# A change to a kernel

A Trainium2 kernel in Tile for eight cores. Each change is traced through the code before it is run; then its result is given, and at the end why.

## The inputs

From the reference program:

~~~python
kernel_name = 'mk_prb_d1_jaxref_r4_a5697a'
_drawn_inputs = setup_float32
def setup_float32(seed: int=0):
    np.random.seed(seed)
    _w = jnp.asarray
    def _L0_attn_setup():
        import jax, jax.numpy as jnp
        import numpy as np
        DIM = 256
        B, N = (8, 1024)
        EPS = 1e-06
        key = jax.random.key(0)
        k1, k2, k3, k4 = jax.random.split(key, 4)
        x = jax.random.normal(k1, (B, N, DIM), dtype=jnp.float32)
        s = 1.0 / np.sqrt(DIM)
        W_qkv = jax.random.uniform(k2, (3 * DIM, DIM), jnp.float32, -s, s)
        W_out = jax.random.uniform(k3, (DIM, DIM), jnp.float32, -s, s)
        b_out = jax.random.uniform(k4, (DIM,), jnp.float32, -s, s)
        return {'x': x, 'W_qkv': W_qkv, 'W_out': W_out, 'b_out': b_out}
    _L0_attn_in = _L0_attn_setup()
    def _L0_ffn_setup():
        import jax, jax.numpy as jnp
        import numpy as np
        B, T, C = (2, 128, 256)
        I = 1024
        E = 8
        K = 2
        key = jax.random.key(0)
        ks = jax.random.split(key, 8)
        s = 0.02
        return {'x': jax.random.normal(ks[0], (B, T, C), jnp.float32), 'Wr1': jax.random.normal(ks[1], (C, C // 4), jnp.float32) * s, 'br1': jnp.zeros((C // 4,), jnp.float32), 'Wr2': jax.random.normal(ks[2], (C // 4, E), jnp.float32) * s, 'br2': jnp.zeros((E,), jnp.float32), 'Ws1': jax.random.normal(ks[3], (C, I), jnp.float32) * s, 'bs1': jnp.zeros((I,), jnp.float32), 'Ws2': jax.random.normal(ks[4], (I, C), jnp.float32) * s, 'bs2': jnp.zeros((C,), jnp.float32), 'We1': jax.random.normal(ks[5], (E, C, I), jnp.float32) * s, 'be1': jnp.zeros((E, I), jnp.float32), 'We2': jax.random.normal(ks[6], (E, I, C), jnp.float32) * s, 'be2': jnp.zeros((E, C), jnp.float32)}
    _L0_ffn_in = _L0_ffn_setup()
    _d = {'L0_attn_x': _L0_attn_in['x'], 'L0_attn_W_qkv': _L0_attn_in['W_qkv'], 'L0_attn_W_out': _L0_attn_in['W_out'], 'L0_attn_b_out': _L0_attn_in['b_out'], 'L0_ffn_Wr1': _L0_ffn_in['Wr1'], 'L0_ffn_br1': _L0_ffn_in['br1'], 'L0_ffn_Wr2': _L0_ffn_in['Wr2'], 'L0_ffn_br2': _L0_ffn_in['br2'], 'L0_ffn_Ws1': _L0_ffn_in['Ws1'], 'L0_ffn_bs1': _L0_ffn_in['bs1'], 'L0_ffn_Ws2': _L0_ffn_in['Ws2'], 'L0_ffn_bs2': _L0_ffn_in['bs2'], 'L0_ffn_We1': _L0_ffn_in['We1'], 'L0_ffn_be1': _L0_ffn_in['be1'], 'L0_ffn_We2': _L0_ffn_in['We2'], 'L0_ffn_be2': _L0_ffn_in['be2']}
    _x0 = _d['L0_attn_x']
    _d['L0_attn_x'] = jax.random.normal(jax.random.fold_in(jax.random.key(0), 1), (8, 512, 256), dtype=_x0.dtype)
    del _x0
    return _d
def setup_float32(seed=0):
    import zlib
    import numpy as np
    out = dict(_drawn_inputs(seed))
    spreads = {'L0_ffn_br1': (0.0, 0.1),
     'L0_ffn_br2': (0.0, 0.1),
     'L0_ffn_bs1': (0.0, 0.1),
     'L0_ffn_bs2': (0.0, 0.1),
     'L0_ffn_be1': (0.0, 0.35),
     'L0_ffn_be2': (0.0, 0.1)}
    factors = {'L0_attn_W_qkv': 3.697, 'L0_attn_W_out': 3.624}
    for name, (base, spread) in spreads.items():
        noise = np.random.default_rng([zlib.crc32(name.encode()), seed]).standard_normal(out[name].shape)
        drawn = base * np.exp(spread * noise) if base else spread * noise
        out[name] = jnp.asarray(drawn.astype(out[name].dtype))
    for name, factor in factors.items():
        out[name] = (out[name] * factor).astype(out[name].dtype)
    return out
def setup_inputs():
    return {k: jnp.asarray(v).astype(jnp.bfloat16) for k, v in setup_float32(0).items()}
~~~

## The kernel

This version passes the check below.

~~~python
import concourse.bass as bass
from concourse import mybir
from concourse.libnrt import CoreAddress, get_dma_mask_from_physical, logical_to_physical_core_id
from concourse.masks import make_identity, make_upper_triangular
BF = mybir.dt.bfloat16
F32 = mybir.dt.float32
I32 = mybir.dt.int32
ALU = mybir.AluOpType
ACTF = mybir.ActivationFunctionType
AX = mybir.AxisListType
ET = mybir.EngineType
GROUPS = [list(range(8))]
E = 8
C2, POOL0, TS, NT = 118, 128, 32, 8
PLACES = (1, 2, 2, 1, 1, 1)
STARTS = [TS * sum(PLACES[:i]) for i in range(len(PLACES))]
SLOTS = POOL0 + TS * NT
MID = SLOTS // 2
FAR = 9000.0
def input_shard_spec():
    return {"L0_attn_x": (("core_a", "core_b", "hbm"), None, None)}
def kernel(tc, ins, outs):
    nc = tc.nc
    x = ins["L0_attn_x"]
    out = outs[0]
    mm = nc.tensor.matmul
    tr = nc.tensor.transpose
    V = nc.vector
    with (
        tc.manual_schedule(engines={ET.PE, ET.Activation, ET.DVE, ET.Pool}),
        tc.sbuf_pool(name="const", bufs=1) as cp,
        tc.sbuf_pool(name="work", bufs=4) as wp,
        tc.psum_pool(name="ph", bufs=3) as ph,
        tc.psum_pool(name="pa", bufs=1) as pa,
        tc.psum_pool(name="py", bufs=2) as py,
    ):
        xs = cp.tile([128, 4, 256], BF, name="xs")
        xv = x[0].rearrange("(t p) c -> p t c", p=128)
        nc.sync.dma_start(xs[:, 0, :], xv[:, 0, :])
        nc.scalar.dma_start(xs[:, 1, :], xv[:, 1, :])
        nc.sync.dma_start(xs[:, 2:4, :], xv[:, 2:4, :])
        wr1 = cp.tile([128, 2, 64], BF, name="wr1")
        nc.sync.dma_start(wr1[:], ins["L0_ffn_Wr1"].rearrange("(k p) j -> p k j", p=128))
        ws1 = cp.tile([128, 2, 1024], BF, name="ws1")
        nc.sync.dma_start(ws1[:], ins["L0_ffn_Ws1"].rearrange("(k p) i -> p k i", p=128))
        br1 = cp.tile([64, 1], BF, name="br1")
        nc.sync.dma_start(br1[:], ins["L0_ffn_br1"][:].unsqueeze(1))
        wr2 = cp.tile([65, 8], BF, name="wr2")
        nc.sync.dma_start(wr2[0:64, :], ins["L0_ffn_Wr2"][:, :])
        nc.sync.dma_start(wr2[64:65, :], ins["L0_ffn_br2"][:].unsqueeze(0))
        bs1 = cp.tile([128, 8], BF, name="bs1")
        nc.sync.dma_start(bs1[:], ins["L0_ffn_bs1"].rearrange("(p b) -> p b", b=8))
        wv = cp.tile([128, 2, 256], BF, name="wv")
        nc.sync.dma_start(wv[:], ins["L0_attn_W_qkv"][512:768, :].rearrange("(t p) c -> p t c", p=128))
        woT = cp.tile([128, 2, 256], BF, name="woT")
        nc.sync.dma_start_transpose(woT[:], ins["L0_attn_W_out"][:, :])
        ws2 = cp.tile([128, 8, 256], BF, name="ws2")
        nc.sync.dma_start(ws2[:], ins["L0_ffn_Ws2"].rearrange("(p b) c -> p b c", b=8))
        wqT = cp.tile([128, 2, 512], BF, name="wqT")
        nc.sync.dma_start_transpose(wqT[:], ins["L0_attn_W_qkv"][0:512, :])
        be1 = cp.tile([128, 8, 8], BF, name="be1")
        nc.sync.dma_start(be1[:], ins["L0_ffn_be1"].rearrange("e (p b) -> p e b", b=8))
        nc.scalar.preload_act_table(ACTF.Sqrt)
        warm = cp.tile([128, 512], BF, name="warm")
        V.memset(warm[:], 0.0)
        ident = cp.tile([128, 128], BF, name="ident")
        make_identity(nc, ident[:])
        utri = cp.tile([128, 128], BF, name="utri")
        make_upper_triangular(nc, utri[:], val=1.0, diag=False)
        iota8 = cp.tile([128, 8], F32, name="iota8")
        nc.gpsimd.iota(iota8[:], pattern=[[1, 8]], base=0, channel_multiplier=0, allow_small_or_imprecise_dtypes=True)
        riota = cp.tile([128, 8], F32, name="riota")
        nc.gpsimd.iota(riota[:], pattern=[[-1, 8]], base=7, channel_multiplier=0, allow_small_or_imprecise_dtypes=True)
        iota = cp.tile([128, SLOTS], BF, name="iota")
        nc.gpsimd.iota(iota[:], pattern=[[1, SLOTS]], base=1 - MID, channel_multiplier=0, allow_small_or_imprecise_dtypes=True)
        eps = cp.tile([128, 1], F32, name="eps")
        V.memset(eps[:], 1e-5)
        onesq = cp.tile([128, 128], BF, name="onesq")
        V.memset(onesq[:], 1.0)
        r1T = cp.tile([65, 512], BF, name="r1T")
        dsel = cp.tile([128, 4, SLOTS], BF, name="dsel")
        dgat = cp.tile([128, 4, SLOTS], BF, name="dgat")
        h2 = cp.tile([128, 8, 128], BF, name="h2")
        bsel = cp.tile([10, 128], BF, name="bsel")
        subv = cp.tile([128, 8], F32, name="subv")
        flov = cp.tile([128, 8], F32, name="flov")
        basev = cp.tile([128, 8], F32, name="basev")
        posv = cp.tile([128, 8], F32, name="posv")
        starts = cp.tile([128, 6], F32, name="starts")
        sizes = cp.tile([128, 6], F32, name="sizes")
        for c, (tile_, vals) in enumerate((
            (subv, [1e6, 1e6, float(C2), 0, 0, 0, 0, 0]),
            (flov, [0, 0, 0.5, 0, 0, 0, 0, 0]),
            (basev, [FAR + 1000.0, FAR + 1000.0, 0] + [float(C2)] * 5),
            (posv, [0] * 8),
            (starts, [float(v) for v in STARTS]),
            (sizes, [float(TS * v) for v in PLACES]),
        )):
            nc.gpsimd.memset(tile_[:], vals[-1])
            for i, v in enumerate(vals):
                if v != vals[-1]:
                    nc.gpsimd.memset(tile_[:, i : i + 1], v)
        b2 = cp.tile([10, 256], BF, name="b2")
        wvo = cp.tile([128, 2, 256], BF, name="wvo")
        xT = cp.tile([128, 2, 512], BF, name="xT")
        wup = py.tile([128, 2, 512], F32, name="wup", tag="y")
        for i in range(8):
            mm(wup[:, i % 2, :], warm[:, 0:128], warm[:], start=True, stop=True)
        xn = cp.tile([128, 4, 256], BF, name="xn")
        st = cp.tile([128, 4, 6], F32, name="st")
        mv = cp.tile([128, 4, 2], F32, name="mv")
        rstd = cp.tile([128, 4], F32, name="rstd")
        def stats(t):
            V.bn_stats(st[:, t, :], xs[:, t, :])
        def aggr(h):
            for t in (2 * h, 2 * h + 1):
                V.bn_aggr(mv[:, t, :], st[:, t, :])
            hv = slice(2 * h, 2 * h + 2)
            nc.scalar.activation(rstd[:, hv], mv[:, hv, 1], ACTF.Sqrt, bias=eps[:])
        def norm(h):
            hv = slice(2 * h, 2 * h + 2)
            V.reciprocal(rstd[:, hv], rstd[:, hv])
            for t in (2 * h, 2 * h + 1):
                V.tensor_scalar(xn[:, t, :], xs[:, t, :], mv[:, t, 0:1], rstd[:, t : t + 1], ALU.subtract, ALU.mult)
        def x_T(j, a, b):
            for t in range(a, b):
                for k in range(2):
                    tr(xtp[j][:, k, (t - a) * 128 : (t - a + 1) * 128], xn[:, t, k * 128 : (k + 1) * 128], ident[:])
        xtp = [ph.tile([128, 2, 128], BF, name=f"xtp{j}", tag="h") for j in range(2)]
        xtp.append(py.tile([128, 2, 256], BF, name="xtp2", tag="y"))
        stats(0)
        stats(1)
        aggr(0)
        stats(2)
        norm(0)
        x_T(0, 0, 1)
        nc.scalar.copy(xT[:, :, 0:128], xtp[0][:])
        x_T(1, 1, 2)
        stats(3)
        aggr(1)
        nc.scalar.preload_act_table(ACTF.Silu)
        V.tensor_copy(xT[:, :, 128:256], xtp[1][:])
        norm(1)
        nc.gpsimd.memset(r1T[64:65, :], 1.0)
        perm = cp.tile([1, 9], I32, name="perm")
        nc.gpsimd.memset(perm[:], 0)
        nc.gpsimd.dma_start(b2[0:8, :], ins["L0_ffn_be2"][:, :])
        nc.gpsimd.dma_start(b2[8:9, :], ins["L0_ffn_bs2"][:].unsqueeze(0))
        nc.gpsimd.dma_start(b2[9:10, :], ins["L0_attn_b_out"][:].unsqueeze(0))
        class Dense:
            def __init__(self, wa, wb, bias, last=True, rank=None):
                self.bias, self.last, self.hts, self.hps, self.yp = bias, last, {}, {}, None
                if rank is None:
                    self.w1 = lambda k, i: wa[:, k, i::8]
                    self.w2 = lambda i: wb[:, i, :]
                else:
                    self.w1 = lambda k, i: wa[:, bass.ds(rank, 1), k, i::8].squeeze(1)
                    self.w2 = lambda i: wb[:, bass.ds(rank, 1), i, :].squeeze(1)
            def fc1(self, i):
                hp = ph.tile([128, 512], F32, name="hp", tag="h")
                for k in range(2):
                    mm(hp[:], self.w1(k, i), xT[:, k, :], start=k == 0, stop=k == 1)
                self.act(i, hp[:])
            def fc1_part(self, i, a, b, hp=None):
                if a == 0:
                    self.hps[i] = ph.tile([128, 512], F32, name="hp", tag="h")[:] if hp is None else hp
                for k in range(2):
                    mm(self.hps[i][:, a:b], self.w1(k, i), xT[:, k, a:b], start=(a == 0 and k == 0), stop=k == 1, skip_group_check=True)
            def act(self, i, hp):
                h = wp.tile([128, 512], BF, name="h")
                nc.scalar.activation(h[:], hp, ACTF.Silu, bias=self.bias(i))
                self.hts[i] = h
            def fc2(self, i):
                if self.yp is None:
                    self.yp = py.tile([128, 4, 256], F32, name="yp", tag="y")
                for t in range(4):
                    mm(self.yp[:, t, :], self.hts[i][:, t * 128 : (t + 1) * 128], self.w2(i),
                       start=(i == 0 and t % 2 == 0), stop=(i == 7 and self.last), skip_group_check=True)
            def steps(self):
                out = []
                for i in range(10):
                    if i < 8:
                        out.append(lambda i=i: self.fc1(i))
                    if i >= 2:
                        out.append(lambda i=i: self.fc2(i - 2))
                return out
        acc = cp.tile([128, 4, 256], F32, name="acc")
        ob = cp.tile([128, 4, 256], BF, name="ob")
        sh = Dense(ws1, ws2, lambda i: bs1[:, i : i + 1])
        S = [lambda f=f, i=i: f(i) for f, i in (
            (sh.fc1, 4), (sh.fc1, 5), (sh.fc2, 0), (sh.fc2, 1), (sh.fc1, 6), (sh.fc2, 2), (sh.fc1, 7), (sh.fc2, 3),
            (sh.fc2, 4), (sh.fc2, 5), (sh.fc2, 6), (sh.fc2, 7))]
        pr = ph.tile([64, 512], F32, name="pr", tag="h")
        def router(a, b):
            for k in range(2):
                mm(pr[:, a:b], wr1[:, k, :], xT[:, k, a:b], start=(a == 0 and k == 0), stop=k == 1, skip_group_check=True)
        early = py.tile([128, 2, 512], F32, name="early", tag="y")
        def parts(blocks, a, b):
            for i in blocks:
                sh.fc1_part(i, a, b, early[:, i % 2, :] if i > 1 else None)
        router(0, 128)
        parts(range(4), 0, 128)
        router(128, 256)
        parts(range(2), 128, 256)
        x_T(2, 2, 4)
        parts(range(2, 4), 128, 256)
        V.tensor_copy(xT[:, :, 256:512], xtp[2][:])
        pw = pa.tile([128, 2, 256], F32, name="pw", tag="pl")
        for m in range(2):
            for k in range(2):
                mm(pw[:, m, :], wv[:, k, m * 128 : (m + 1) * 128], woT[:, k, :], start=k == 0, stop=k == 1)
        router(256, 512)
        V.memset(bsel[:], 0.0)
        V.tensor_copy(bsel[:, C2:POOL0], ident[0:10, 0:10])
        V.memset(h2[:, :, C2:POOL0], 0.0)
        V.tensor_scalar(r1T[0:64, :], pr[:], br1[:], 0.0, ALU.add, ALU.max)
        V.tensor_copy(wvo[:], pw[:])
        parts(range(4), 256, 512)
        for i in range(4):
            sh.act(i, sh.hps[i])
        pl = ph.tile([128, 4, 8], F32, name="pl", tag="h")
        for t in range(4):
            mm(pl[:, t, :], r1T[:, t * 128 : (t + 1) * 128], wr2[:], start=True, stop=True)
        lg = cp.tile([128, 4, 8], F32, name="lg")
        V.tensor_copy(lg[:], pl[:])
        mx = cp.tile([128, 4, 8], F32, name="mx")
        mi = cp.tile([128, 4, 8], mybir.dt.uint32, name="mi")
        for t in range(4):
            V.max(mx[:, t, :], lg[:, t, :])
        for t in range(4):
            V.max_index(mi[:, t, :], mx[:, t, :], lg[:, t, :])
        sm = cp.tile([128, 4, 8], F32, name="sm")
        V.tensor_tensor(sm[:], mx[:], mx[:, :, 0:1].to_broadcast([128, 4, 8]), ALU.subtract)
        mif = cp.tile([128, 4, 2], F32, name="mif")
        V.tensor_copy(mif[:], mi[:, :, 0:2])
        th = cp.tile([128, 4, 8], F32, name="th")
        nc.scalar.activation(th[:], sm[:], ACTF.Tanh, scale=0.5)
        sel = cp.tile([128, 2, 4, 8], F32, name="sel")
        iota8b = iota8[:].unsqueeze(1).to_broadcast([128, 4, 8])
        for j in range(2):
            V.tensor_tensor(sel[:, j], iota8b, mif[:, :, j : j + 1].to_broadcast([128, 4, 8]), ALU.is_equal)
        mb = cp.tile([128, 4, 8], BF, name="mb")
        V.tensor_tensor(mb[:], sel[:, 0], sel[:, 1], ALU.add)
        dn = cp.tile([128, 4, 8], F32, name="dn")
        V.tensor_scalar(dn[:], th[:], -1.0, 1.0, ALU.mult, ALU.add)
        V.reciprocal(dn[:], dn[:])
        for j in range(4):
            S[j]()
        pp = pa.tile([128, 5, 8], F32, name="pp", tag="pl")
        mm(pp[:, 0:4, :], utri[:], mb[:], start=True, stop=False, skip_group_check=True)
        for t in range(4):
            mm(pp[:, t + 1 : 5, :], onesq[:], mb[:, t : t + 1, :].to_broadcast([128, 4 - t, 8]), start=False, stop=t == 3, skip_group_check=True)
        S[4]()
        S[5]()
        S[6]()
        cnt = cp.tile([128, 5, 8], F32, name="cnt")
        V.tensor_copy(cnt[:], pp[:])
        ex = cp.tile([128, 4, 8], F32, name="ex")
        V.scalar_tensor_tensor(ex[:], th[:], 1.0, dn[:], ALU.add, ALU.mult)
        key = cp.tile([128, 8], F32, name="key")
        V.scalar_tensor_tensor(key[:], cnt[:, 4, :], 8.0, riota[:], ALU.mult, ALU.add)
        sme = cp.tile([128, 4], F32, name="sme")
        V.tensor_reduce(sme[:], ex[:], AX.X, ALU.add)
        cmp_ = cp.tile([128, 8, 8], F32, name="cmp_")
        V.tensor_tensor(cmp_[:], key[:].unsqueeze(1).to_broadcast([128, 8, 8]), key[:].unsqueeze(2).to_broadcast([128, 8, 8]), ALU.is_gt)
        V.reciprocal(sme[:], sme[:])
        rank = cp.tile([128, 8], F32, name="rank")
        V.tensor_reduce(rank[:], cmp_[:], AX.X, ALU.add)
        gd = cp.tile([128, 4], F32, name="gd")
        V.tensor_tensor(gd[:], ex[:, :, 0], ex[:, :, 1], ALU.subtract)
        R = cp.tile([128, 8, 8], F32, name="R")
        V.tensor_tensor(R[:], rank[:].unsqueeze(1).to_broadcast([128, 8, 8]), iota8[:].unsqueeze(2).to_broadcast([128, 8, 8]), ALU.is_equal)
        V.tensor_tensor(gd[:], gd[:], sme[:], ALU.mult)
        pe_ = cp.tile([1, 8, 8], F32, name="pe_")
        V.tensor_tensor(pe_[:], R[0:1], iota8[0:1].unsqueeze(1).to_broadcast([1, 8, 8]), ALU.mult)
        S[7]()
        S[8]()
        tp = cp.tile([128, 4], F32, name="tp")
        nc.scalar.activation(tp[:], gd[:], ACTF.Tanh, scale=0.25)
        nR = cp.tile([128, 8, 8], F32, name="nR")
        V.tensor_tensor(nR[:], R[:], cnt[:, 4, :].unsqueeze(1).to_broadcast([128, 8, 8]), ALU.mult)
        with nc.allow_low_precision(reason="small integers"):
            V.tensor_reduce(perm[:, 0:8], pe_[:], AX.X, ALU.add)
        _, er = nc.values_load_multi_w_load_instructions(
            perm[:, 0:3], engines=(ET.SP,), min_val=0, max_val=7,
            skip_runtime_bounds_check_because="a permutation of 0..7 built from compares")
        w1 = [cp.tile([128, 2, 1024], BF, name=f"w1_{r}") for r in range(9)]
        w2 = [cp.tile([128, 8, 256], BF, name=f"w2_{r}") for r in range(9)]
        def load(j, e, parts=(1, 2)):
            if 1 in parts:
                nc.sync.dma_start(w1[j][:], ins["L0_ffn_We1"][bass.ds(e, 1), :, :].rearrange("o (k p) i -> p (o k) i", p=128))
            if 2 in parts:
                nc.sync.dma_start(w2[j][:], ins["L0_ffn_We2"][bass.ds(e, 1), :, :].rearrange("o (p b) c -> p (o b) c", b=8))
        for r in (0, 2, 1):
            load(r, er[r])
        b1x = cp.tile([128, 8, 8, 8], F32, name="b1x")
        for r in range(E):
            nc.gpsimd.tensor_tensor(b1x[:, r], be1[:].rearrange("p e b -> p b e"), R[:, r, :].unsqueeze(1).to_broadcast([128, 8, 8]), ALU.mult)
        b1R = cp.tile([128, 8, 8], F32, name="b1R")
        nS = cp.tile([128, 8], F32, name="nS")
        V.tensor_reduce(nS[:], nR[:], AX.X, ALU.add)
        S[9]()
        exc = cp.tile([128, 8], F32, name="exc")
        V.tensor_tensor(exc[:], nS[:], subv[:], ALU.subtract)
        p12 = cp.tile([128, 2, 4], F32, name="p12")
        V.tensor_tensor(exc[:], exc[:], flov[:], ALU.max)
        V.tensor_scalar(p12[:, 0], tp[:], 0.5, 0.5, ALU.mult, ALU.add)
        V.tensor_scalar(p12[:, 1], tp[:], -0.5, 0.5, ALU.mult, ALU.add)
        dpos = cp.tile([128, 5, 6], F32, name="dpos")
        V.tensor_tensor(dpos[:], starts[:].unsqueeze(1).to_broadcast([128, 5, 6]), exc[:, 2:7].unsqueeze(2).to_broadcast([128, 5, 6]), ALU.subtract)
        step = cp.tile([128, 5, 6], F32, name="step")
        def place(r):
            V.scalar_tensor_tensor(step[:, r - 2], dpos[:, r - 2], posv[:, r : r + 1], sizes[:], ALU.is_lt, ALU.mult,
                                   accum_out=posv[:, r + 1 : r + 2])
        wj = cp.tile([128, 2, 4, 8], F32, name="wj")
        w = cp.tile([128, 4, 8], F32, name="w")
        place(2)
        for j in range(2):
            V.tensor_tensor(wj[:, j], sel[:, j], p12[:, j].unsqueeze(2).to_broadcast([128, 4, 8]), ALU.mult)
        place(3)
        V.tensor_tensor(w[:], wj[:, 0], wj[:, 1], ALU.add)
        place(4)
        S[10]()
        S[11]()
        sc = cp.tile([128, 2, 4], F32, name="sc")
        qT = cp.tile([128, 2, 512], BF, name="qT")
        kk = cp.tile([128, 4, 256], BF, name="kk")
        for h in range(2):
            pq = ph.tile([128, 2, 256], F32, name="pq", tag="h")
            for t in range(2):
                for k in range(2):
                    mm(pq[:, t, :], xT[:, k, (2 * h + t) * 128 : (2 * h + t + 1) * 128], wqT[:, k, 256:512], start=k == 0, stop=k == 1)
            V.tensor_scalar(kk[:, 2 * h : 2 * h + 2, :], pq[:], 0.0, 1e-6, ALU.max, ALU.add)
        for m in range(2):
            pq = ph.tile([128, 512], F32, name="pq", tag="h")
            for k in range(2):
                mm(pq[:], wqT[:, k, m * 128 : (m + 1) * 128], xT[:, k, :], start=k == 0, stop=k == 1)
            V.tensor_scalar(qT[:, m, :], pq[:], 0.0, 1e-6, ALU.max, ALU.add)
        V.tensor_reduce(b1R[:], b1x[:], AX.X, ALU.add)
        xk = cp.tile([128, 2, 256], BF, name="xk")
        pk = ph.tile([128, 2, 256], F32, name="pk", tag="h")
        for m in range(2):
            for t in range(4):
                mm(pk[:, m, :], xn[:, t, m * 128 : (m + 1) * 128], kk[:, t, :], start=t == 0, stop=t == 3)
        nc.scalar.copy(xk[:], pk[:])
        ks = cp.tile([128, 2], BF, name="ks")
        pks = pa.tile([128, 2], F32, name="pks", tag="pl")
        for m in range(2):
            for t in range(4):
                mm(pks[:, m : m + 1], kk[:, t, m * 128 : (m + 1) * 128], onesq[:, 0:1], start=t == 0, stop=t == 3)
        V.tensor_copy(ks[:], pks[:])
        def shared(t):
            V.tensor_tensor(acc[:, t, :], sh.yp[:, t, :], xs[:, t, :], ALU.add)
        offb = cp.tile([128, 8], F32, name="offb")
        tt = cp.tile([1, 5, 5], F32, name="tt")
        y8 = cp.tile([128, 8, 8], F32, name="y8")
        rt = cp.tile([1, 5], F32, name="rt")
        offE = cp.tile([128, 8], F32, name="offE")
        oh = cp.tile([1, 5, 6], F32, name="oh")
        sE = cp.tile([128, 4, 8], F32, name="sE")
        sx = cp.tile([128, 2, 32], F32, name="sx")
        pexp = cp.tile([1, 5], I32, name="pexp")
        s0 = cp.tile([128, 8], F32, name="s0")
        bump = cp.tile([128, 8], F32, name="bump")
        ovr = cp.tile([1, 8], F32, name="ovr")
        some = cp.tile([1, 8], F32, name="some")
        place(5)
        shared(0)
        place(6)
        V.tensor_scalar(some[:], exc[0:1, :], 0.0, None, ALU.is_gt)
        V.tensor_tensor(tt[:], posv[0:1, 3:8].unsqueeze(1).to_broadcast([1, 5, 5]), starts[0:1, 1:6].unsqueeze(2).to_broadcast([1, 5, 5]), ALU.is_le)
        V.tensor_tensor(offb[:], posv[:], basev[:], ALU.add)
        V.tensor_reduce(rt[:], tt[:], AX.X, ALU.add)
        V.tensor_tensor(y8[:], R[:].rearrange("p r e -> p e r"), offb[:].unsqueeze(1).to_broadcast([128, 8, 8]), ALU.mult)
        V.tensor_tensor(oh[:], rt[:].unsqueeze(2).to_broadcast([1, 5, 6]), iota8[0:1, 0:6].unsqueeze(1).to_broadcast([1, 5, 6]), ALU.is_equal)
        V.tensor_reduce(offE[:], y8[:], AX.X, ALU.add)
        V.tensor_tensor(oh[:], oh[:], perm[:, 2:8].unsqueeze(1).to_broadcast([1, 5, 6]), ALU.mult)
        shared(1)
        with nc.allow_low_precision(reason="small integers"):
            V.tensor_reduce(pexp[:], oh[:], AX.X, ALU.add)
        V.tensor_tensor(sE[:], cnt[:, 0:4, :], offE[:].unsqueeze(1).to_broadcast([128, 4, 8]), ALU.add)
        shared(2)
        V.tensor_tensor(sx[:], sel[:].rearrange("p j t e -> p j (t e)"),
                        sE[:].rearrange("p t e -> p (t e)").unsqueeze(1).to_broadcast([128, 2, 32]), ALU.mult)
        shared(3)
        _, et = nc.values_load_multi_w_load_instructions(
            pexp[:], engines=(ET.SP,), min_val=0, max_val=7, skip_runtime_bounds_check_because="an expert, from compares")
        b1s = cp.tile([128, NT // 4, 1024], BF, name="b1s")
        owner = [j for j, n in enumerate(PLACES) for _ in range(n)]
        for j in range(len(PLACES)):
            e = er[2] if j == 0 else et[j - 1]
            for n in range(NT):
                if owner[n] == j:
                    nc.sync.dma_start(b1s[TS * (n % 4) : TS * (n % 4 + 1), n // 4, :],
                                      ins["L0_ffn_be1"][bass.ds(e, 1), :].to_broadcast([TS, 1024]))
            if j:
                load(2 + j, e, (1,))
        for j in range(1, len(PLACES)):
            load(2 + j, et[j - 1], (2,))
        dj = cp.tile([128, 2, 4, SLOTS], BF, name="dj")
        def dispatch():
            for t in range(4):
                for j in range(2):
                    V.tensor_scalar(dj[:, j, t, :], iota[:], sc[:, j, t : t + 1], p12[:, j, t : t + 1], ALU.is_equal, ALU.mult)
            V.tensor_tensor(dgat[:], dj[:, 0], dj[:, 1], ALU.add)
            V.tensor_scalar(dsel[:], dgat[:], 0.0, None, ALU.is_gt)
            V.tensor_copy(dgat[:, :, C2 : C2 + 8], w[:])
            V.memset(dgat[:, :, C2 + 8 : POOL0], 1.0)
        wov = cp.tile([128, 4, 6], F32, name="wov")
        def overflow_flag():
            lim = cp.tile([1, 2, 8], F32, name="lim")
            V.tensor_tensor(lim[:, 0], riota[0:1, :], ovr[:], ALU.mult)
            V.scalar_tensor_tensor(lim[:, 1], iota8[0:1, :], -1.0, ovr[:], ALU.add, ALU.mult)
            flag = cp.tile([1, 2], I32, name="flag")
            with nc.allow_low_precision(reason="small integers"):
                V.tensor_reduce(flag[:], lim[:], AX.X, ALU.max)
            V.tensor_scalar(flag[:, 0:1], flag[:, 0:1], -1, 5, ALU.mult, ALU.add)
            return flag
        def overflow_gates():
            gov = cp.tile([128, 2, 4], F32, name="gov")
            V.tensor_scalar(gov[:], sc[:], SLOTS - MID + 0.5, None, ALU.is_gt)
            V.scalar_tensor_tensor(gov[:], sc[:], FAR + 900.0 - MID, gov[:], ALU.is_lt, ALU.mult)
            V.tensor_tensor(gov[:], gov[:], p12[:], ALU.mult)
            for j in range(2):
                V.tensor_tensor(wj[:, j], sel[:, j], gov[:, j].unsqueeze(2).to_broadcast([128, 4, 8]), ALU.mult)
            wo_ = cp.tile([128, 4, 8], F32, name="wo_")
            V.tensor_tensor(wo_[:], wj[:, 0], wj[:, 1], ALU.add)
            wox = cp.tile([128, 4, 6, 8], F32, name="wox")
            for t in range(4):
                V.tensor_tensor(wox[:, t], R[:, 2:8, :], wo_[:, t, :].unsqueeze(1).to_broadcast([128, 6, 8]), ALU.mult)
            V.tensor_reduce(wov[:].rearrange("p t r -> p (t r)"), wox[:].rearrange("p t r e -> p (t r) e"), AX.X, ALU.add)
        D0 = Dense(w1[0], w2[0], lambda i: b1R[:, 0, i : i + 1])
        S = D0.steps()
        S[0]()
        S[1]()
        mo = cp.tile([128, 2, 256], BF, name="mo")
        pk = ph.tile([128, 2, 256], F32, name="pk", tag="h")
        for m in range(2):
            for k in range(2):
                mm(pk[:, m, :], xk[:, k, m * 128 : (m + 1) * 128], wvo[:, k, :], start=k == 0, stop=k == 1)
        nc.scalar.copy(mo[:], pk[:])
        pd = pa.tile([128, 4], F32, name="pd", tag="pl")
        for t in range(4):
            for k in range(2):
                mm(pd[:, t : t + 1], qT[:, k, t * 128 : (t + 1) * 128], ks[:, k : k + 1], start=k == 0, stop=k == 1)
        z = cp.tile([128, 4], F32, name="z")
        V.tensor_scalar(z[:], pd[:], 1e-6, None, ALU.add)
        wR = cp.tile([128, 4, 2], F32, name="wR")
        wx = cp.tile([128, 4, 2, 8], F32, name="wx")
        V.tensor_reduce(s0[:], sx[:].rearrange("p j (t e) -> p (j t) e", e=8), AX.X, ALU.add)
        V.tensor_tensor(ovr[:], offb[0:1, :], nS[0:1, :], ALU.add)
        V.tensor_scalar(bump[:], s0[:], C2 - 0.5, float(POOL0 - C2), ALU.is_gt, ALU.mult)
        V.scalar_tensor_tensor(ovr[:], ovr[:], SLOTS - POOL0 + C2 + 0.5, some[:], ALU.is_gt, ALU.mult)
        V.reciprocal(z[:], z[:])
        V.scalar_tensor_tensor(sc[:].rearrange("p j t -> p (j t)"), s0[:], 1.0 - MID, bump[:], ALU.add, ALU.add)
        S[2]()
        S[3]()
        S[4]()
        patt = py.tile([128, 4, 256], F32, name="patt", tag="y")
        for t in range(4):
            for k in range(2):
                mm(patt[:, t, :], qT[:, k, t * 128 : (t + 1) * 128], mo[:, k, :], start=k == 0, stop=k == 1)
        dispatch()
        for t in range(4):
            V.tensor_tensor(wx[:, t], R[:, 0:2, :], w[:, t, :].unsqueeze(1).to_broadcast([128, 2, 8]), ALU.mult)
        V.tensor_reduce(wR[:].rearrange("p t r -> p (t r)"), wx[:].rearrange("p t r e -> p (t r) e"), AX.X, ALU.add)
        for t in range(4):
            V.scalar_tensor_tensor(acc[:, t, :], patt[:, t, :], z[:, t : t + 1], acc[:, t, :], ALU.mult, ALU.add)
        for j in range(5, 11):
            S[j]()
        xg = cp.tile([128, 2, SLOTS], BF, name="xg")
        def gather(m):
            gp = ph.tile([128, SLOTS], F32, name="gp", tag="h")
            for t in range(4):
                mm(gp[:], xn[:, t, m * 128 : (m + 1) * 128], dsel[:, t, :], start=t == 0, stop=t == 3)
            V.tensor_copy(xg[:, m, :], gp[:])
        gT = cp.tile([128, SLOTS // 128, 512], BF, name="gT")
        def gates_T(c0, c1):
            gps = ph.tile([128, c1 - c0, 512], BF, name="gps", tag="h")
            for c in range(c0, c1):
                for t in range(4):
                    tr(gps[:, c - c0, t * 128 : (t + 1) * 128], dgat[:, t, c * 128 : (c + 1) * 128], ident[:])
            V.tensor_copy(gT[:, c0:c1, :], gps[:])
        ys = cp.tile([128, SLOTS // 128, 256], BF, name="ys")
        hbs = {}
        def r2_fc1(g):
            hp = ph.tile([128, 4, 128], F32, name="hp", tag="h")
            for i in range(4):
                for k in range(2):
                    mm(hp[:, i, :], w1[2][:, k, 4 * g + i :: 8], xg[:, k, 0:POOL0], start=k == 0, stop=k == 1)
            hb = wp.tile([128, 4, 128], F32, name="hb", tag="hb")
            V.tensor_tensor(hb[:], hp[:], b1R[:, 2, 4 * g : 4 * g + 4].unsqueeze(2).to_broadcast([128, 4, 128]), ALU.add)
            hbs[g] = hb
        def r2_act(g):
            nc.scalar.activation(h2[:, 4 * g : 4 * g + 4, 0:C2], hbs[g][:, :, 0:C2], ACTF.Silu)
        def r2_fc2():
            y = pa.tile([128, 256], F32, name="y2", tag="pl")
            mm(y[:], bsel[:], b2[:], start=True, stop=False)
            for i in range(8):
                mm(y[:], h2[:, i, :], w2[2][:, i, :], start=False, stop=i == 7)
            V.tensor_copy(ys[:, 0, :], y[:])
        hq = cp.tile([128, NT // 4, 1024], BF, name="hq")
        h4 = cp.tile([128, NT // 4, 8, 128], BF, name="h4")
        def sm_fc1(b, g):
            hp = ph.tile([128, 512], F32, name="hp", tag="h")
            for k in range(2):
                for n in range(4):
                    o = n * TS
                    mm(hp[o : o + TS, :], xg[:, k, POOL0 + b * 128 + o : POOL0 + b * 128 + o + TS],
                       w1[2 + owner[4 * b + n]][:, k, g * 512 : (g + 1) * 512],
                       start=k == 0, stop=k == 1, tile_position=(0, o), skip_group_check=True)
            hb = wp.tile([128, 512], F32, name="hb", tag="hb")
            V.tensor_tensor(hb[:], hp[:], b1s[:, b, g * 512 : (g + 1) * 512], ALU.add)
            hbs[b, g] = hb
        def sm_act(b, g):
            nc.scalar.activation(hq[:, b, g * 512 : (g + 1) * 512], hbs[b, g][:], ACTF.Silu)
        def sm_T(b):
            pt = ph.tile([128, 8, 128], BF, name="ptq", tag="h")
            for i in range(8):
                tr(pt[:, i, :], hq[:, b, i::8], ident[:])
            V.tensor_copy(h4[:, b], pt[:])
        def sm_fc2(b):
            y = (ph if b else pa).tile([128, 256], F32, name="y4", tag="h" if b else "pl")
            for i in range(8):
                for n in range(4):
                    o = n * TS
                    mm(y[o : o + TS, :], h4[:, b, i, o : o + TS], w2[2 + owner[4 * b + n]][:, i, :],
                       start=i == 0, stop=i == 7, tile_position=(0, o), skip_group_check=True)
            V.tensor_copy(ys[:, 1 + b, :], y[:])
        yl = {}
        hh = cp.tile([128, 2, 8, 256], BF, name="hh")
        def r1_fc1(h, i):
            hp = ph.tile([128, 256], F32, name="hp", tag="h")
            for k in range(2):
                mm(hp[:], w1[1][:, k, i::8], xT[:, k, h * 256 : (h + 1) * 256], start=k == 0, stop=k == 1)
            nc.scalar.activation(hh[:, h, i, :], hp[:], ACTF.Silu, bias=b1R[:, 1, i : i + 1])
        def r1_fc1q(q, i):
            hp = ph.tile([128, 128], F32, name="hp", tag="h")
            for k in range(2):
                mm(hp[:], w1[1][:, k, i::8], xT[:, k, q * 128 : (q + 1) * 128], start=k == 0, stop=k == 1)
            nc.scalar.activation(hh[:, 1, i, (q - 2) * 128 : (q - 1) * 128], hp[:], ACTF.Silu, bias=b1R[:, 1, i : i + 1])
        def r1_fc2(t, i):
            if i == 0:
                yl[t] = (pa if t == 2 else py).tile([128, 256], F32, name="yl", tag="pl" if t == 2 else "y")
            mm(yl[t][:], hh[:, t // 2, i, (t % 2) * 128 : (t % 2 + 1) * 128], w2[1][:, i, :], start=i == 0, stop=i == 7)
        def final(t):
            V.scalar_tensor_tensor(ob[:, t, :], yl[t][:], wR[:, t, 1:2], acc[:, t, :], ALU.mult, ALU.add)
        def into_acc(t, psum, gate):
            V.scalar_tensor_tensor(acc[:, t, :], psum, wR[:, t, gate : gate + 1], acc[:, t, :], ALU.mult, ALU.add)
        S[11]()
        gather(0)
        S[12]()
        gather(1)
        S[13]()
        gates_T(0, 2)
        r2_fc1(0)
        S[14]()
        r2_fc1(1)
        S[15]()
        gates_T(2, 3)
        r2_act(0)
        r2_act(1)
        for t in range(3):
            into_acc(t, D0.yp[:, t, :], 0)
        r1_fc1(0, 0)
        r1_fc1(0, 1)
        r2_fc2()
        into_acc(3, D0.yp[:, 3, :], 0)
        r1_fc1(0, 2)
        sm_fc1(0, 0)
        sm_fc1(0, 1)
        r1_fc1(0, 3)
        sm_act(0, 0)
        sm_act(0, 1)
        for i in range(3):
            r1_fc2(0, i)
        sm_fc1(1, 0)
        sm_fc1(1, 1)
        flag = overflow_flag()
        r1_fc1(0, 4)
        sm_act(1, 0)
        sm_act(1, 1)
        for i in range(2):
            r1_fc2(1, i)
        sm_T(0)
        r1_fc1(0, 5)
        r1_fc2(1, 2)
        r1_fc2(0, 3)
        r1_fc2(1, 3)
        r1_fc1(0, 6)
        r1_fc2(0, 4)
        r1_fc2(1, 4)
        sm_T(1)
        lo, hi = (
            nc.values_load(flag[:, j : j + 1], engines=(ET.PE, ET.Activation, ET.DVE, ET.Pool, ET.SP), min_val=0, max_val=5 + j,
                           skip_runtime_bounds_check_because="ranks from compares of 0..7")
            for j in range(2)
        )
        r1_fc1(0, 7)
        r1_fc2(0, 5)
        r1_fc2(1, 5)
        r1_fc1q(2, 0)
        r1_fc2(0, 6)
        r1_fc2(1, 6)
        r1_fc2(0, 7)
        into_acc(0, yl[0][:], 1)
        r1_fc2(1, 7)
        def past(r):
            return nc.values_load(perm[:, bass.ds(r + 2, 1)], engines=(ET.SP,), min_val=0, max_val=7,
                                  skip_runtime_bounds_check_because="a permutation of 0..7, then 0")
        load(8, past(lo))
        with tc.If(hi > 0, preferred_fallthrough_block=True):
            overflow_gates()
            with tc.For_i(lo, hi) as rr:
                dd = Dense(w1[8], w2[8], lambda i: b1R[:, 2:8, i][:, bass.ds(rr, 1)])
                for f in dd.steps():
                    f()
                for t in range(4):
                    V.scalar_tensor_tensor(acc[:, t, :], dd.yp[:, t, :], wov[:, t, bass.ds(rr, 1)], acc[:, t, :], ALU.mult, ALU.add)
                load(8, past(rr + 1))
        for i in range(1, 4):
            r1_fc1q(2, i)
        sm_fc2(0)
        into_acc(1, yl[1][:], 1)
        sm_fc2(1)
        r1_fc1q(2, 4)
        comb = {}
        def combine(t, c):
            if t % 2 == 0 and c == 0:
                comb[t] = py.tile([128, 2, 256], F32, name="comb", tag="y")
                comb[t + 1] = comb[t]
            mm(comb[t][:, t % 2, :], gT[:, c, t * 128 : (t + 1) * 128], ys[:, c, :], start=(c == 0 and t % 2 == 0), stop=c == 2,
               skip_group_check=True)
        def add(t):
            V.tensor_tensor((ob if t < 2 else acc)[:, t, :], comb[t][:, t % 2, :], acc[:, t, :], ALU.add)
        for t in range(4):
            for c in range(2):
                combine(t, c)
            if t % 2:
                for u in (t - 1, t):
                    combine(u, 2)
                for u in (t - 1, t):
                    add(u)
                r1_fc1q(2, 4 + t)
                r1_fc1q(*((2, 6) if t == 1 else (3, 0)))
        for i in range(8):
            r1_fc2(2, i)
            if i < 7:
                r1_fc1q(3, i + 1)
        final(2)
        for n in range(2):
            cs = slice(n * 128, (n + 1) * 128)
            yh = py.tile([128, 128], F32, name="yh", tag="y")
            for i in range(8):
                mm(yh[:], hh[:, 1, i, 128:256], w2[1][:, i, cs], start=i == 0, stop=i == 7)
            V.scalar_tensor_tensor(ob[:, 3, cs], yh[:], wR[:, 3, 1:2], acc[:, 3, cs], ALU.mult, ALU.add)
        every = cp.tile([128, 8, 4, 256], BF, name="every")
        outv = out.rearrange("r (t p) c -> p r t c", p=128)
        pieces = [(t, t + 1) for t in range(4)]
        with tc.collective(replica_groups=GROUPS, shared_outs=[every[:]], sems=len(pieces)) as cc:
            for arm in tc.SwitchCoreId(engines=[ET.Pool, ET.SP], n=128):
                me = arm.logical % 8
                phys = [logical_to_physical_core_id(arm.logical - me + r, arm.node_id_4) for r in range(8)]
                to = CoreAddress.from_physical(phys[0])
                mask = [get_dma_mask_from_physical(p, phys[0]) for p in phys]
                if me == 0:
                    cc.wait_entry_barrier(synchronizes=[])
                for ch, (a, b) in enumerate(pieces):
                    if me:
                        cc.remote_dma(every[:, me, a:b, :], ob[:, a:b, :], remote_sem=cc.sems[ch], pid=to.pnc,
                                      routing_id=to.rid, dma_engine_mask=mask[me])
                    else:
                        nc.gpsimd.dma_start(outv[:, 0, a, :], ob[:, a, :])
                        cc.wait_inc(cc.sems[ch], sum(bin(mk).count("1") for mk in mask[1:]), acquire=[every[:, 1:8, a:b, :]])
                        for t in range(a, b):
                            nc.sync.dma_start(outv[:, 1:8, t, :], every[:, 1:8, t, :])
~~~

## The check

Each version is built for the chip and then run in the instruction-level simulator with its race detector on. The run must end, and the outputs must be finite and agree with the reference within bounds. A version can fail by a data race, a semaphore race, a deadlock, NaN or inf, wrong values, a read of memory that it has not written, or a refusal by the build. The simulator fills memory that was never written with NaN and refuses most reads of bytes that still belong to an earlier tile. Tile gives a tile its slot at its first write; tiles of one tag take their slots in the order in which the code first writes them, while other ready work may be reordered; a deadlock over slots is found when the kernel is built.

## Change 1, to the kernel above

~~~diff
--- before.py
+++ after.py
@@ -142,7 +142,7 @@
         V.tensor_copy(xT[:, :, 128:256], xtp[1][:])
         norm(1)
         nc.gpsimd.memset(r1T[64:65, :], 1.0)
-        perm = cp.tile([1, 9], I32, name="perm")
+        perm = cp.tile([1, 10], I32, name="perm")
         nc.gpsimd.memset(perm[:], 0)
         nc.gpsimd.dma_start(b2[0:8, :], ins["L0_ffn_be2"][:, :])
         nc.gpsimd.dma_start(b2[8:9, :], ins["L0_ffn_bs2"][:].unsqueeze(0))
@@ -284,8 +284,8 @@
         _, er = nc.values_load_multi_w_load_instructions(
             perm[:, 0:3], engines=(ET.SP,), min_val=0, max_val=7,
             skip_runtime_bounds_check_because="a permutation of 0..7 built from compares")
-        w1 = [cp.tile([128, 2, 1024], BF, name=f"w1_{r}") for r in range(9)]
-        w2 = [cp.tile([128, 8, 256], BF, name=f"w2_{r}") for r in range(9)]
+        w1 = [cp.tile([128, 2, 1024], BF, name=f"w1_{r}") for r in range(10)]
+        w2 = [cp.tile([128, 8, 256], BF, name=f"w2_{r}") for r in range(10)]
         def load(j, e, parts=(1, 2)):
             if 1 in parts:
                 nc.sync.dma_start(w1[j][:], ins["L0_ffn_We1"][bass.ds(e, 1), :, :].rearrange("o (k p) i -> p (o k) i", p=128))
@@ -296,7 +296,7 @@
         b1x = cp.tile([128, 8, 8, 8], F32, name="b1x")
         for r in range(E):
             nc.gpsimd.tensor_tensor(b1x[:, r], be1[:].rearrange("p e b -> p b e"), R[:, r, :].unsqueeze(1).to_broadcast([128, 8, 8]), ALU.mult)
-        b1R = cp.tile([128, 8, 8], F32, name="b1R")
+        b1R = cp.tile([128, 9, 8], F32, name="b1R")
         nS = cp.tile([128, 8], F32, name="nS")
         V.tensor_reduce(nS[:], nR[:], AX.X, ALU.add)
         S[9]()
@@ -336,7 +336,7 @@
             for k in range(2):
                 mm(pq[:], wqT[:, k, m * 128 : (m + 1) * 128], xT[:, k, :], start=k == 0, stop=k == 1)
             V.tensor_scalar(qT[:, m, :], pq[:], 0.0, 1e-6, ALU.max, ALU.add)
-        V.tensor_reduce(b1R[:], b1x[:], AX.X, ALU.add)
+        V.tensor_reduce(b1R[:, 0:8, :], b1x[:], AX.X, ALU.add)
         xk = cp.tile([128, 2, 256], BF, name="xk")
         pk = ph.tile([128, 2, 256], F32, name="pk", tag="h")
         for m in range(2):
@@ -406,7 +406,7 @@
             V.tensor_scalar(dsel[:], dgat[:], 0.0, None, ALU.is_gt)
             V.tensor_copy(dgat[:, :, C2 : C2 + 8], w[:])
             V.memset(dgat[:, :, C2 + 8 : POOL0], 1.0)
-        wov = cp.tile([128, 4, 6], F32, name="wov")
+        wov = cp.tile([128, 4, 7], F32, name="wov")
         def overflow_flag():
             lim = cp.tile([1, 2, 8], F32, name="lim")
             V.tensor_tensor(lim[:, 0], riota[0:1, :], ovr[:], ALU.mult)
@@ -428,7 +428,8 @@
             wox = cp.tile([128, 4, 6, 8], F32, name="wox")
             for t in range(4):
                 V.tensor_tensor(wox[:, t], R[:, 2:8, :], wo_[:, t, :].unsqueeze(1).to_broadcast([128, 6, 8]), ALU.mult)
-            V.tensor_reduce(wov[:].rearrange("p t r -> p (t r)"), wox[:].rearrange("p t r e -> p (t r) e"), AX.X, ALU.add)
+            for t in range(4):
+                V.tensor_reduce(wov[:, t, 0:6], wox[:, t], AX.X, ALU.add)
         D0 = Dense(w1[0], w2[0], lambda i: b1R[:, 0, i : i + 1])
         S = D0.steps()
         S[0]()
@@ -610,14 +611,20 @@
                                   skip_runtime_bounds_check_because="a permutation of 0..7, then 0")
         load(8, past(lo))
         with tc.If(hi > 0, preferred_fallthrough_block=True):
+            load(9, past(lo + 1))
             overflow_gates()
-            with tc.For_i(lo, hi) as rr:
-                dd = Dense(w1[8], w2[8], lambda i: b1R[:, 2:8, i][:, bass.ds(rr, 1)])
+            yo = py.tile([128, 4, 256], F32, name="yo", tag="y")
+            def past_pool(rr, j):
+                dd = Dense(w1[j], w2[j], lambda i: b1R[:, 2:9, i][:, bass.ds(rr, 1)])
+                dd.yp = yo
                 for f in dd.steps():
                     f()
                 for t in range(4):
                     V.scalar_tensor_tensor(acc[:, t, :], dd.yp[:, t, :], wov[:, t, bass.ds(rr, 1)], acc[:, t, :], ALU.mult, ALU.add)
-                load(8, past(rr + 1))
+            past_pool(lo, 8)
+            with tc.For_i(lo + 1, hi) as rr:
+                past_pool(rr, 9)
+                load(9, past(rr + 1))
         for i in range(1, 4):
             r1_fc1q(2, i)
         sm_fc2(0)
~~~

### Trace

1. The diff, hunk by hunk.
 - `perm` grows from [1, 9] to [1, 10] I32; the memset still covers `perm[:]`.
 - `w1` and `w2` get a tenth tile each, 4096 B per partition apiece, in pool `const`.
 - `b1R` grows to [128, 9, 8]; its reduce now writes `b1R[:, 0:8, :]`.
 - `wov` grows to [128, 4, 7]; its single reduce becomes four, into `wov[:, t, 0:6]`.
 - In the `If`: a new `load(9, past(lo + 1))` on SP, one PSUM tile `yo` (tag "y", two banks), the first overflow rank peeled with `w1[8]`/`w2[8]`, and a loop from `lo + 1` using `w1[9]`/`w2[9]`.

2. Space. The growth is about 8 KiB per partition. Large const tiles:
 - The loads from `xs` to `be1` are about 14.8 KB; from `warm` to `b2` about 12.8 KB; from `wvo` to `ob` about 11.5 KB.
 - The router tiles are about 2.6 KB, and twenty expert tiles are 81,920 B.
 - `b1x` through `w` are about 3 KB, `qT`/`kk`/`xk` about 5.2 KB, the placement tiles about 1.2 KB, `b1s` and `dj` 10,240 B.
 - The overflow tiles, `mo` and `wx` are about 2.5 KB; `xg`, `gT`, `ys` 6,144 B; `hq`, `h4`, `hh` 16,384 B; `every` 16,384 B.
 - `work` holds four `h` (4,096 B) and four `hb` (8,192 B).

 The sum is about 197,000 B. The Trainium skill's SBUF page gives about 208 KiB usable, 212,992 B, so roughly 16 KB remain. The PSUM pools stay at 3 + 1 + 2×2 = 8 banks, since `yo` is [128, 4, 256] F32, 4 KiB, the size the tag already has.

3. Do the reduce shapes still match? `b1x` is [128, 8, 8, 8] and reduces to [128, 8, 8], the shape of `b1R[:, 0:8, :]`. `wox[:, t]` is [128, 6, 8] and reduces to [128, 6], the shape of `wov[:, t, 0:6]`. Both are F32 in SBUF on the vector engine. `b1R` row 8 and `wov` column 6 are written by nobody, so every dynamic index needs its range.

4. The range of `lo` and `hi`. `flag[0] = 5 - max((7 - r) * ovr)` and `flag[1] = max((r - 1) * ovr)`.
 - With no overflow, `lo` = 5 and `hi` = 0, and the `If` is skipped.
 - With only rank 2 over, `lo` = 0 and `hi` = 1.
 - With ranks 3 and 6 over, `lo` = 1 and `hi` = 5.
 - With only rank 7 over, `lo` = 5 and `hi` = 6.

 `basev` and `subv` hold ranks 0 and 1 out through `some`: `exc` there is max(n - 1e6, 0) = 0. So inside the `If`, 0 ≤ `lo` < `hi` ≤ 6.

5. The dynamic reads.
 - `past(lo + 1)` indexes `perm[lo + 3]`, 8 at most, inside ten entries that the memset filled.
 - In the loop `rr` is at most 5, so `past(rr + 1)` reaches `perm[8]`, `b1R[:, 2:9, i]` reaches row 7, and `wov` reaches column 5.
 - If a static bound allows `rr` = 6, taken from `lo + 1`, then `perm[9]`, seven `b1R` rows and seven `wov` columns cover it.

 The unwritten row and column are thus inside the bounds, yet no executed trip reads them.

6. Is the arithmetic the same? Take `lo` = 1, `hi` = 5. Before the `If`, `load(8, past(1))` fetches `perm[3]`, rank 3. `load(9, past(2))` fetches `perm[4]`. The peeled call uses `w1[8]` with `b1R` row 3 and `wov` column 1, which is rank 3. Loop trip `rr` = 2 uses `w1[9]` = `perm[4]` with row 4 and column 2; its tail loads `perm[5]` for `rr` = 3. The last trip, `rr` = 4, uses `perm[6]`, rank 6, then loads an unused `perm[7]`. Ranks inside the span without overflow carry gate 0. Each rank meets its own weights.

7. Does an empty loop hurt? For one overflowing rank, `lo + 1 == hi`, a case the earlier loop never had because `lo < hi`. If the loop tests before its body, nothing runs. Whether it does is not shown. A body run once anyway would have gate 0 for ranks up to `rr` = 5, with weights loaded by `load(9, ...)`; only `lo` = 5 would touch unwritten bytes. How likely is overflow at all? Normalised rows times `Wr1` at 0.02 give hidden values of spread about 0.32; after the relu and `Wr2` at 0.02 the logits vary by a few hundredths, against `br2` of spread 0.1. Choices concentrate on a few experts, and the two most popular are handled densely, so the pool is probably not overrun. This stays a small risk.

8. Slots of tag "y" in the `If`. Live before it are `yl[0]` and `yl[1]`. `into_acc(0, yl[0][:], 1)` is traced before the `If`, which frees one slot. `into_acc(1, ...)` comes after `sm_fc2(0)`, so `yl[1]` keeps the other. `yo` takes the free slot once, and no other "y" tile is first written inside the branch. After it, `comb` takes the slot of `yo` or `yl[1]`. No cycle appears.

9. `yo` is now written by every call rather than a fresh tile. Can a matmul overwrite it while the vector engine still reads it? Between the peeled call and the loop, the tile's access history gives the write-after-read wait. Between trips, the loop's back edge is a drain plus an all-engine barrier. Accumulation restarts too: `start=(i == 0 and t % 2 == 0)` fires at t = 0 and t = 2, one per bank, and the PSUM page says such a matmul clears the whole bank's bits; t = 1 and t = 3 then find them clear and overwrite.

10. The weight buffers. `w1[9]`/`w2[9]` are first written inside the `If`, as `wov` is, and their reads follow in the same branch. The tail `load(9, ...)` overwrites what the trip's matmuls read; tile tracking orders the DMA after them, and the back-edge barrier orders the next trip's reads after it. `w1[8]` is written once, before the `If`. The SP loads from `perm` read a tile whose writers are long done. The scratch tags "h" in `ph` and `wp` are consumed within each call, so the extra call merely cycles them.

11. Neighbours. `overflow_gates()` now follows the SP load but runs on the vector engine, so its four reduces stay ahead of the peeled `wov` read in program order, with tracked dependencies. The bias pointer `b1R[:, 2:9, i][:, bass.ds(lo, 1)]` is [128, 1] in SBUF, legal for an activation; `lo` is loaded on all five engines.

12. Weighing. No certain fault was found. The riskiest new access is the reuse of `yo` by both the peeled call and the loop, closed by tile tracking, the back-edge barrier and the `start` flags; the remaining doubt is the empty loop, met only if exactly one rank overflows. The forecast is a pass.

Verdict before the run: it passes the check (chance of passing: 80 in 100).

### Result

The version passed the check.

## Why change 1 passed

A near version deadlocked:

~~~text
concourse.bass_interp.DeadlockException: Deadlock detected!
Tile yp_970 (needed by I-932, BassTileConditionalBlock from kernel.py::613) is waiting for a slot of tag 'y' of pool 'py' (bufs=2); only 1 of that tag's slots is held (by yl_862), but this control-flow block can't start until as many are free as its body uses.
If the tiles on a line above must be live at the same time, raise bufs= for their tag or give some of them another tag.
Core 0, ins I-1137, InstMatmult from kernel.py::541 deadlocked waiting for instruction I-932, BassTileConditionalBlock from kernel.py::613 to start in instruction I-1137
[cut]
~~~

From that version to this one:

~~~diff
--- before.py
+++ after.py
@@ -614,6 +614,8 @@
             load(9, past(lo + 1))
             overflow_gates()
+            yo = py.tile([128, 4, 256], F32, name="yo", tag="y")
             def past_pool(rr, j):
                 dd = Dense(w1[j], w2[j], lambda i: b1R[:, 2:9, i][:, bass.ds(rr, 1)])
+                dd.yp = yo
                 for f in dd.steps():
                     f()
~~~

The easiest place to break is the supply of slots for tag "y" in `py`, which has `bufs=2`. When the `If` is met, `into_acc(0, yl[0][:], 1)` has already read `yl[0]`. `into_acc(1, yl[1][:], 1)` is coded after the branch, so `yl[1]` still holds the other slot. One slot is free.

The deciding rule comes from the message: a control-flow block "can't start until as many are free as its body uses". This version's body first writes one tile of that tag, `yo = py.tile([128, 4, 256], F32, name="yo", tag="y")`. The line `dd.yp = yo` stops `fc2` from taking its own, because `if self.yp is None` is then false. One needed, one free.

In the near version those two lines are missing. The peeled `past_pool(lo, 8)` and the loop's `past_pool(rr, 9)` each create a `yp`, so the body uses two. Its message says "only 1 of that tag's slots is held (by yl_862)"; yl_862 is `yl[1]`, the only `yl` of that tag whose last read is coded after the block. The second slot cannot come free, since the read that releases it stands after the block and `manual_schedule` keeps the vector engine in the written order. The original kernel had one `Dense` in the `If`, so one slot sufficed.

Sharing `yo` stays correct: `start` at t = 0 and t = 2 with i = 0 clears each bank again (the PSUM page), and the vector reads come before that, by Tile's tracking after the peeled call and by the loop's back-edge barrier between trips.

On a chip. No chip run of this version is shown, and a pass in the simulator leaves that open.

The trace in hindsight. Step 8 decided it: `yl[1]` keeps one "y" slot, and `yo` takes the other once. It did not know that a block waits for all its slots before starting, but its count is the one that matters. Step 12 ranks the reuse of `yo` above this slot count, though the near version broke on the slots.

Step 4 is false in part: "`basev` and `subv` hold ranks 0 and 1 out through `some`". `basev` gives those ranks 10000, which makes the `ovr` compare against 374.5 true. `subv` alone, through `exc` = 0 and `some` = 0, holds them out. The range found there stands.

The result settles space, shapes and slots. Step 7 left the loop's test open; whether any run entered the branch is not shown, so the result does not settle the empty loop.

To carry over. When a loop trip is peeled inside a Tile `If`, count the slots of each tag for the tiles that the whole block first writes (at most `bufs`: the many "h" tiles of `ph` here cycle through three), the nested loop included, against the slots still free before the block, with tiles whose last read must come after it counted as held.
